# A change to a kernel

A Trainium2 kernel in raw Bass. Each change is traced through the code before it is run; then its result is given, and at the end why.

## The inputs

From the reference program:

~~~python
kernel_name = 'mk_adaln_ffn_d2_seqx_r4_dd6d52'
~~~

The reference program's inputs, by name, type and shape:

~~~text
x: float32 [128, 64, 1024]
cond_128: float32 [128, 128]
fside_S_0: float32 [64]
L0_cond_W0: float32 [128, 128]
L0_cond_b0: float32 [128]
L0_cond_W1: float32 [128, 128]
L0_cond_b1: float32 [128]
L0_cond_W2: float32 [128, 8]
L0_cond_b2: float32 [8]
L0_cond_weight: float32 [8, 64, 64, 1]
L0_cond_bias_k: float32 [8, 64]
L0_ffn_A: float32 [1024, 128]
L0_ffn_B: float32 [1024, 128]
L0_ffn_bias: float32 [1024]
L1_cond_weight: float32 [64, 16, 9]
L1_cond_c_weight: float32 [64, 128]
L1_ffn_W_up: float32 [1024, 1024]
L1_ffn_gate_w: float32 [4, 1024]
L1_ffn_expert_bias: float32 [4]
L1_ffn_lora_A: float32 [4, 8, 1024]
L1_ffn_lora_B: float32 [4, 1024, 8]
~~~

## The kernel

This version passes the check below. Parts that the changes do not touch are left out, as marked.

~~~python
import concourse.bass as bass
from concourse import mybir
from contextlib import ExitStack
NB = 128
C = 64
L = 1024
RK = 128
E = 4
R = 8
NG = 4
NS = 32
NT = 64
CW = 292
HW = 384
XR = 6
BLK = [("A11", "c", 0), ("A11", "s", 0), ("A12", "c", 1), ("S2", "s", 1), ("A12", "s", 2), ("S1", "s", 3),
       ("S3", "c", 0), ("S3", "s", 4), ("A22", "c", 1), ("A22", "s", 5), ("S4", "s", 6)]
NBK = 11
WO = [0, 2, 1, 3, 4, 5, 6]
def adaln_ffn(nc, xT, xP, mlp, wkx, Bd, Ad, biasP, ccT, fsX, Td, Wcd, Wsd, Ld, ebias, out):
    fp32 = mybir.dt.float32
    f32r = mybir.dt.float32r
    ALU = mybir.AluOpType
    ACT = mybir.ActivationFunctionType
    AX = mybir.AxisListType
    agbD = nc.dram_tensor("agb_scratch", (NB, C), fp32, kind="Internal").ap()
    aggD = nc.dram_tensor("agg_scratch", (NB, C, C), fp32, kind="Internal").ap()
    ctx = ExitStack()
    with ctx:
        place = {"": (nc.sbuf_base + 31) // 32 * 32}
        def sb(name, shape, dt=fp32):
            size = 4
            for n in shape[1:]:
                size *= n
            place[name] = place[""]
            place[""] += (size + 31) // 32 * 32
            assert place[""] <= nc.sbuf_usable_end, (name, place[""], nc.sbuf_usable_end)
            return nc.alloc_sbuf_tensor_at(name, shape, dt, offset=place[name])
        def over(name, base, shape, start=0, dt=fp32):
            return nc.alloc_sbuf_tensor_at(name, shape, dt, offset=place[base] + 4 * start)
        Wsh = sb("Wsh", [128, 7, 4, HW], f32r)
# ... lines 42 to 58 left out
        agg = sb("agg", [128, 2, 128])
        cbX = sb("cbX", [128, NG, NB])
        csB = sb("csB", [128, 1])
        fsB = sb("fsB", [128, NG])
        ebb = sb("ebb", [128, E])
        wts = sb("wts", [128, E])
        low = sb("low", [128, 1])
        xTh = sb("xTh", [128, 4, 256], f32r)
        xTl = sb("xTl", [128, 4, 256], f32r)
        xTr = over("xTr", "xTl", [128, 4, 256])
        u = sb("u", [128, 256])
        agb = sb("agb", [128, 256])
        v = over("v", "u", [128, 256])
# ... lines 72 to 78 left out
        yh = sb("yh", [128, 7, 4, 128], f32r)
# ... lines 80 to 88 left out
        M = [ctx.enter_context(nc.psum_tensor(f"M{i}", [128, 512], fp32)) for i in range(3)]
        G = ctx.enter_context(nc.psum_tensor("G", [128, 512], fp32))
        H = ctx.enter_context(nc.psum_tensor("H", [128, 512], fp32))
        F = [ctx.enter_context(nc.psum_tensor(f"F{i}", [128, 512], fp32)) for i in range(3)]
# ... lines 93 to 103 left out
        att = small[:, 672:680]
        atn = small[:, 680:688]
        nmx = small[:, 688:689]
        ssum = small[:, 689:690]
        rs = small[:, 690:691]
        ccs = small[:, 704:768]
        agbs = small[:, 768:832]
        ats = over("ats", "Xh", [128, 24], 1024)
        atsT = over("atsT", "Xh", [24, 128], 1056, f32r)
        wkr = over("wkr", "yh", [24, C * C + C])
        wks = over("wks", "yh", [24, C * C + C], 0, f32r)
        stage = over("stage", "x1", [128, C * C], 2 * 8 * 129)
        ccX = over("ccX", "yl", [128, NG, 8, 16], 1088)
        onesr = over("onesr", "yl", [128, 128], 1600, f32r)
        Xr2 = over("Xr2", "yl", [128, 8, 129], 1728)
        BW = 4 * HW
        xTh2 = over("xTh2", "Wsh", [128, 4, 256], 0, f32r)
        xTl2 = over("xTl2", "Wsh", [128, 4, 256], BW, f32r)
        xTr2 = over("xTr2", "Wsh", [128, 4, 256], BW)
        xTr3 = over("xTr3", "Wsh", [128, 4, 256], 2 * BW)
        xTr4 = over("xTr4", "Wsh", [128, 4, 256], 3 * BW)
        Xh2 = over("Xh2", "Wsh", [128, 3, 8, 64], 4 * BW, f32r)
        Xl2 = over("Xl2", "Wsh", [128, 3, 8, 64], 5 * BW, f32r)
        Xd2 = over("Xd2", "Wsh", [128, 3, 8, 64], 5 * BW)
        y0 = over("y0", "Wsh", [128, 2, 4, 128], 6 * BW)
        wkh = over("wkh", "Wsh", [24, C * C + C], 4 * BW, f32r)
        Lr = over("Lr", "Wsl", [96, L], 5 * BW)
        def sem(name):
            return ctx.enter_context(nc.semaphore(name))
        g_con, g_wk, g_cc = (sem(n) for n in ("g_con", "g_wk", "g_cc"))
        d_mlp, d_wk, d_b, d_a, d_bi, d_cc, d_fs, d_t, d_l, d_eb = (
            sem(n) for n in ("d_mlp", "d_wk", "d_b", "d_a", "d_bi", "d_cc", "d_fs", "d_t", "d_l", "d_eb"))
        d_wc = [sem(f"d_wc{k}") for k in range(2)]
        d_w11, d_w12, d_w22, d_w21 = (sem(n) for n in ("d_w11", "d_w12", "d_w22", "d_w21"))
        d_z, d_z01, d_z10, d_z11, d_abw, d_gw, d_gw2, d_ag, d_gg = (
            sem(n) for n in ("d_z", "d_z01", "d_z10", "d_z11", "d_abw", "d_gw", "d_gw2", "d_ag", "d_gg"))
        d_x = [sem(f"d_x{j}") for j in range(XR)]
        d_st = [sem(f"d_st{j}") for j in range(XR)]
        d_rx = [sem(f"d_rx{q}") for q in range(2)]
        p_mlp, p_ag, p_agb, p_cs, p_cb = (sem(n) for n in ("p_mlp", "p_ag", "p_agb", "p_cs", "p_cb"))
        p_u, p_tu, p_v, p_o, p_p, p_c, p_m, p_zt, p_dl = (sem(n) for n in ("p_u", "p_tu", "p_v", "p_o", "p_p", "p_c", "p_m", "p_zt", "p_dl"))
        a_mlp, a_wk, a_b, a_ag, a_a, a_t, a_l, a_wc, a_w = (sem(n) for n in ("a_mlp", "a_wk", "a_b", "a_ag", "a_a", "a_t", "a_l", "a_wc", "a_w"))
        a_txh, a_u, a_tu, a_vh, a_xr, a_xs, a_bi, a_pc, a_yh, a_cp, a_zt = (
            sem(n) for n in ("a_txh", "a_u", "a_tu", "a_vh", "a_xr", "a_xs", "a_bi", "a_pc", "a_yh", "a_cp", "a_zt"))
        v_mlp, v_wk, v_ag, v_agb, v_b, v_cs, v_a, v_t, v_cb, v_l, v_wc, v_tt, v_w = (
            sem(n) for n in ("v_mlp", "v_wk", "v_ag", "v_agb", "v_b", "v_cs", "v_a", "v_t", "v_cb", "v_l", "v_wc", "v_tt", "v_w"))
        v_txl, v_v, v_vl, v_x1, v_d, v_xr, v_xs, v_ty, v_s, v_yl, v_ux, v_z, v_f = (
            sem(n) for n in ("v_txl", "v_v", "v_vl", "v_x1", "v_d", "v_xr", "v_xs", "v_ty", "v_s", "v_yl", "v_ux", "v_z", "v_f"))
        AGB = (M[0], M[1], M[2], G, H, F[0], F[1], M[0])
        def wkc(j):
            return slice(1024 * j, 1024 * j + (1024 if j < 3 else 1088))
        def bankA(s):
            return M[s % 2]
        def bankB(s):
            return M[1 - s % 2]
        def obank(s, i):
            if s == 0:
                return (F[0], F[1], M[0], M[1])[i]
            if s == 1:
                return (H, M[1], F[0], F[1])[i]
            return F[i % 2]
        def pbank(s, g):
            if s == 0:
                return G if g == 1 else M[2]
            return M[2] if g < 2 else G
        def slot(s, name):
            pb, pc_ = (2, 4) if s % 2 == 0 else (4, 2)
            return {"A11": 0, "A12": 1, "S3": pb, "A22": pb + 1, "S1": pc_, "S2": pc_ + 1, "S4": 6}[name]
        def Yr(s, name):
            return yr[:, slot(s, name)]
        def yA(s):
            return y0[:, 0:2] if s == 0 else yr[:, 0:2]
        def xsrc(s, h):
            if s == 0:
                return (xTr, xTr2)[h]
            if s == 1:
                return (xTr3, xTr4)[h]
            return xTr
        def xh(s, h):
            return xTh2 if s < 2 and h == 1 else xTh
        def xl(s, h):
            return xTl2 if s < 2 and h == 1 else xTl
        def raw(s, q):
            return Xr2 if s == 0 and q == 1 else Xr
        def XH(s, q):
            return Xh2 if s == 0 and q == 1 else Xh
        def XL(s, q):
            return Xl2 if s == 0 and q == 1 else Xl
        def XD(s, q):
            return Xd2 if s == 0 and q == 1 else Xd
        def x1_half(s, i):
            o = x1[:, (2 * s + i // 2) % XR]
            return o[:, 0:4, 1:129] if i % 2 == 0 else o[:, 4:8, 0:128]
        def x1_part(t, c):
            o = x1[:, t % XR]
            if c == 1:
                return o.rearrange("p r a -> p (r a)")[:, 388:644]
            return o[:, 0:3, 1:129] if c == 0 else o[:, 5:8, 0:128]
        block = ctx.enter_context(nc.Block())
        @block.sync
        def _(sp):
            def load_xT(s, h):
                if s >= NS:
                    return
                if s == 0:
                    sp.dma_start(xsrc(0, h)[:, :, :], xT[0, :, 4 * h:4 * h + 4, :]).then_inc((d_z, d_z01)[h], 16)
                    return
                if s == 1:
                    sp.dma_start(xsrc(1, h)[:, :, :], xT[1, :, 4 * h:4 * h + 4, :]).then_inc((d_z10, d_z11)[h], 16)
                    return
                if s == 2 and h == 0:
                    sp.wait_ge(p_u, 3)
                else:
                    sp.wait_ge(p_u, 2 * s + h)
                sp.dma_start(xTr[:, :, :], xT[s, :, 4 * h:4 * h + 4, :]).then_inc(d_z, 16)
            def load_x(t):
                if t >= NT:
                    return
                if t >= XR:
                    sp.wait_ge(d_st[t % XR], 16 * (t // XR))
                sp.dma_start(x1[:, t % XR], xP[t]).then_inc(d_x[t % XR], 16)
            def load_agb(s):
                if s >= NS:
                    return
                sp.wait_ge(v_v, s)
                if s == 1:
                    sp.wait_ge(d_abw, 16)
                src = agbD[4 * s:4 * s + 4, :].rearrange("(a b) o -> a (b o)", a=1).broadcast_to([128, 256])
                sp.dma_start(agb[:, :], src).then_inc(d_ag, 16)
            def load_agg(s):
                if s >= NS:
                    return
                sp.wait_ge(p_v, s)
                if s == 2:
                    sp.wait_ge(d_gw, 16)
                    sp.wait_ge(d_gw2, 16)
                for h in range(2):
                    src = aggD[4 * s + h:4 * s + 4:2, :, :].rearrange("t i o -> i t o")
                    sp.dma_start(agg[64 * h:64 * h + 64, :, 64 * h:64 * h + 64], src).then_inc(d_gg, 16)
            def rx0():
                sp.wait_ge(v_x1, 2)
                for b in range(4):
                    sp.dma_start(raw(0, 0)[:, b, :], x1[16 * b:16 * b + 16, 0, :, :]).then_inc(d_rx[0], 16)
            def load_agg1(b):
                sp.wait_ge(p_v, 1)
                h, t = b % 2, b // 2
                sp.dma_start(agg[64 * h:64 * h + 64, t, 64 * h:64 * h + 64],
                             stage[4 + b:5 + b, :].rearrange("p (i o) -> p i o", i=C)).then_inc(d_gg, 16)
            def w12():
                sp.dma_start(Wsr[:, 3], Wsd[1]).then_inc(d_w12, 16)
            def w22():
                sp.dma_start(Wsr[:, 6], Wsd[3]).then_inc(d_w22, 16)
            def x0():
                sp.wait_ge(v_ag, 2)
                sp.wait_ge(a_ag, 6)
                load_x(0)
            def agg_out():
                sp.wait_ge(v_ag, 2)
                sp.wait_ge(a_ag, 6)
                w = 2 * 8 * 129
                sp.dma_start(aggD.rearrange("n i o -> n (i o)")[:, 0:w], stage[:, 0:w]).then_inc(d_gw, 16)
                sp.dma_start(aggD.rearrange("n i o -> n (i o)")[:, w:C * C], stage[:, w:C * C]).then_inc(d_gw2, 16)
            def load_x2(t):
                sp.wait_ge(d_gw if t < 4 else d_gw2, 16)
                sp.wait_ge(d_gg, 128)
                load_x(t)
# ... lines 270 to 281 left out
            def store(t):
                s, q = t // 2, t % 2
                sp.wait_ge(v_f, 6 * s + (6 if q == 0 else 5))
                sp.dma_start(out[t], x1[:, t % XR]).then_inc(d_st[t % XR], 16)
            def last_store(t, r0, r1, n):
                sp.wait_ge(v_f, 6 * (NS - 1) + n)
                sp.dma_start(out[t][:, r0:r1, :], x1[:, t % XR, r0:r1, :]).then_inc(d_st[t % XR], 16)
            sp.dma_start(pack, mlp).then_inc(d_mlp, 16)
            sp.dma_start(wkr[:, :], wkx).then_inc(d_wk, 16)
            load_xT(0, 0)
            load_xT(0, 1)
            sp.dma_start(Br[:, :, :], Bd).then_inc(d_b, 16)
            sp.dma_start(ccs, ccT).then_inc(d_cc, 16)
            sp.dma_start(fsB[:, :], fsX).then_inc(d_fs, 16)
            sp.dma_start(ebb[:, :], ebias.rearrange("(a n) -> a n", a=1).broadcast_to([128, E])).then_inc(d_eb, 16)
            sp.dma_start(Ar[:, :, :], Ad).then_inc(d_a, 16)
            sp.dma_start(Tr[:, :, 0:2, :], Td).then_inc(d_t, 16)
            sp.dma_start(biasb[:, :], biasP.rearrange("(o n) -> o n", o=1).broadcast_to([128, L])).then_inc(d_bi, 16)
            for k in range(2):
                sp.dma_start(Wcr[:, 4 * k:4 * k + 4, :], Wcd[:, 4 * k:4 * k + 4, :]).then_inc(d_wc[k], 16)
# ... lines 302 to 345 left out
            last_store(NT - 2, 5, 8, 6)
            for j in range(XR):
                sp.wait_ge(d_st[j], 16 * ((NT - 1 - j) // XR + (2 if j in ((NT - 1) % XR, (NT - 2) % XR) else 1)))
        @block.gpsimd
        def _(pool):
            pool.memset(ident[:, :], 0.0).then_inc(g_con, 1)
            pool.memset(low[:, :], 1.0).then_inc(g_con, 1)
            pool.wait_ge(g_con, 1)
            pool.affine_select(out=ident[:, :], in_=ident[:, :], compare_op=ALU.not_equal,
                               fill=1.0, base=0, pattern=[[-1, 128]], channel_multiplier=1).then_inc(g_con, 1)
            pool.wait_ge(g_con, 2)
            pool.affine_select(out=low[:, 0:1], in_=low[:, 0:1], compare_op=ALU.is_ge, fill=0.0, base=-16,
                               pattern=[[0, 1]], channel_multiplier=1).then_inc(g_con, 1)
            pool.memset(agg[:, :, :], 0.0).then_inc(g_con, 1)
            pool.wait_ge(d_wk, 16)
            pool.tensor_copy(wkh[:, wkc(0)], wkr[:, wkc(0)]).then_inc(g_wk, 1)
            pool.tensor_copy(wkh[:, wkc(1)], wkr[:, wkc(1)]).then_inc(g_wk, 1)
            pool.memset(onesr[:, :].bitcast(fp32), 1.0).then_inc(g_con, 1)
            for i in range(E):
                pool.memset(wts[:, i:i + 1], float(E - i)).then_inc(g_con, 1)
            pool.wait_ge(d_cc, 16)
            pool.tensor_copy(ccX[:, :, :, :], ccs.rearrange("p (g c) -> p g c", g=NG).unsqueeze(2).broadcast_to([128, NG, 8, 16])).then_inc(g_cc, 1)
        @block.scalar
        def _(act):
            def copy(dst, src):
                return act.activation(dst, src, ACT.Copy)
            def txh(s, h):
                if s >= NS:
                    return
                if s == 0:
                    act.wait_ge((d_z, d_z01)[h], 16)
                elif s == 1:
                    act.wait_ge((d_z10, d_z11)[h], 16)
                    act.wait_ge(p_u, h + 1)
                else:
                    act.wait_ge(d_z, 16 * (2 * (s - 2) + h + 2))
                copy(xh(s, h)[:, :, :], xsrc(s, h)[:, :, :]).then_inc(a_txh, 1)
            def ut(s):
                if s >= NS:
                    return
                act.wait_ge(p_u, 2 * s + 2)
                if s > 0:
                    act.wait_ge(v_vl, s)
                copy(u[:, :], F[2][:, 0:256]).then_inc(a_u, 1)
            def tuu(s):
                if s >= NS:
                    return
                act.wait_ge(p_tu, s + 1)
                copy(u[:, :], F[2][:, 0:256]).then_inc(a_tu, 1)
            def vhi(s):
                if s >= NS:
                    return
                act.wait_ge(v_v, s + 1)
                copy(vh[:, :, :, :, :].rearrange("p q g b n -> p b (q g) n"),
                     v[:, :].rearrange("p (b g n) -> p b g n", b=4, g=4)).then_inc(a_vh, 1)
            def bias(s, i):
                if s >= NS:
                    return
                if s == 0:
# ... lines 405 to 408 left out
                    else:
                        act.wait_ge(a_ag, i + 4)
                elif s == 1:
                    if i == 0:
                        act.wait_ge(a_ag, 3)
                    elif i == 1:
                        act.wait_ge(v_x1, 4)
# ... lines 416 to 419 left out
                else:
                    act.wait_ge(v_x1, 4 * s + i - 1)
                copy(obank(s, i)[:, :], biasb[:, 512 * (i % 2):512 * (i % 2) + 512]).then_inc(a_bi, 1)
            def xs(s, q):
                if s >= NS:
                    return
                act.wait_ge(v_d, 2 * s + q + 1)
                copy(XH(s, q)[:, 2], raw(s, q)[:, :, 1:128:2])
                copy(XH(s, q)[:, 0:2], XD(s, q)[:, 0:2]).then_inc(a_xs, 1)
            def xsr(s, q=1):
                if s >= NS:
                    return
                act.wait_ge(d_rx[q], 128 * (s + 1))
                if s > 0:
                    act.wait_ge(p_c, 4 * s + 2)
                copy(XH(s, q)[:, 2], raw(s, q)[:, :, 1:128:2]).then_inc(a_xr, 1)
            def xsd(s, q=1):
                if s >= NS:
                    return
                act.wait_ge(v_d, 2 * s + q + 1)
                copy(XH(s, q)[:, 0:2], XD(s, q)[:, 0:2]).then_inc(a_xs, 1)
            def pc(s, g):
                if s >= NS:
# ... lines 443 to 465 left out
            def hA(s):
                if s >= NS:
                    return
                act.wait_ge(v_ty, 4 * s + 2)
                copy(yh[:, 0:2], yA(s)).then_inc(a_yh, 1)
            def hB(s):
                if s >= NS:
                    return
                act.wait_ge(v_s, 4 * s + 2)
                j = slot(s, "S3")
                copy(yh[:, j:j + 2], yr[:, j:j + 2]).then_inc(a_yh, 1)
            def hC(s):
                if s >= NS:
                    return
                act.wait_ge(v_s, 4 * s + 3)
                j = slot(s, "S1")
                copy(yh[:, j:j + 2], yr[:, j:j + 2]).then_inc(a_yh, 1)
            def h4(s):
                act.wait_ge(v_s, 4 * s + 4)
                copy(yh[:, 6], yr[:, 6]).then_inc(a_yh, 1)
            def cpGH(s):
                act.wait_ge(p_m, NBK * s + 1)
                if s == 0:
                    act.wait_ge(v_x1, 5)
                else:
                    act.wait_ge(v_f, 6 * (s - 1) + 4)
                copy(H[:, 0:CW], G[:, 0:CW]).then_inc(a_cp, 1)
            def cpAB(s):
                act.wait_ge(p_m, NBK * s + 2)
                if s == 0:
                    act.wait_ge(v_x1, 6)
                else:
                    act.wait_ge(v_f, 6 * (s - 1) + 3)
                copy(bankB(s)[:, 0:HW], bankA(s)[:, 0:HW]).then_inc(a_cp, 1)
            def cpCD(s):
                act.wait_ge(p_m, NBK * s + 8)
                act.wait_ge(v_f, 6 * s + 1)
                copy(bankA(s)[:, 0:HW], M[2][:, 0:HW]).then_inc(a_cp, 1)
            def zt(t):
                act.wait_ge(p_zt, t + 1)
                copy(zst[:, :], (M[2] if t % 2 == 0 else G)[0:96, 0:128]).then_inc(a_zt, 1)
            def evac(c):
                act.wait_ge(p_ag, c + 1)
                copy(stage[:, 512 * c:512 * c + 512], AGB[c][:, :]).then_inc(a_ag, 1)
            def wc(k):
                act.wait_ge(d_wc[k], 16)
                copy(Wch[:, 4 * k:4 * k + 4, :], Wcr[:, 4 * k:4 * k + 4, :]).then_inc(a_wc, 1)
            def w(n):
                j = WO[n]
# ... lines 515 to 532 left out
                if j == 6:
                    act.wait_ge(d_w22, 16)
                    act.wait_ge(v_s, 4)
                    act.wait_ge(v_yl, 2)
                copy(Wsh[:, j], Wsr[:, j]).then_inc(a_w, 1)
            def rx0():
                act.wait_ge(v_x1, 2)
                for b in range(4):
                    act.dma_start(raw(0, 0)[:, 4 + b, :], x1[64 + 16 * b:80 + 16 * b, 0, :, :]).then_inc(d_rx[0], 16)
            def gg(b):
                act.wait_ge(v_ag, 2)
                act.wait_ge(a_ag, 6)
                act.wait_ge(g_con, 5)
                h, t = b % 2, b // 2
                act.dma_start(agg[64 * h:64 * h + 64, t, 64 * h:64 * h + 64],
                              stage[b:b + 1, :].rearrange("p (i o) -> p i o", i=C)).then_inc(d_gg, 16)
            def rx_last():
                act.wait_ge(v_xs, 2 * NS - 1)
                for b in range(2, 4):
                    act.dma_start(raw(NS - 1, 1)[:, 4 + b, :], x1[64 + 16 * b:80 + 16 * b, (2 * NS - 1) % XR, :, :]).then_inc(d_rx[1], 16)
            def ah():
                act.wait_ge(d_a, 16)
                copy(Ah[:, :, :], Ar[:, :, :]).then_inc(a_a, 1)
            def w11():
                act.dma_start(Wsr[:, 0], Wsd[0]).then_inc(d_w11, 16)
            def w21():
                act.dma_start(Wsr[:, 2], Wsd[2]).then_inc(d_w21, 16)
            def lora():
                act.dma_start(Lr[:, :], Ld).then_inc(d_l, 16)
            def agb_out():
                act.wait_ge(v_agb, 1)
                act.dma_start(agbD, agbs).then_inc(d_abw, 16)
            def th():
                act.wait_ge(v_t, 1)
                copy(Th[:, :, :, :], Tr[:, :, :, :]).then_inc(a_t, 1)
            def xsr0():
                act.wait_ge(p_cb, 1)
                act.wait_ge(d_abw, 16)
                xsr(0, 0)
            def lh():
                act.wait_ge(d_l, 16)
                copy(Ls[:, :], Lr[:, :]).then_inc(a_l, 1)
            act.wait_ge(p_mlp, 1)
            act.activation(h1, F[2][:, 0:128], ACT.Gelu, bias=b0s).then_inc(a_mlp, 1)
            act.wait_ge(p_mlp, 2)
            act.activation(h2, F[2][:, 128:256], ACT.Gelu, bias=b1s).then_inc(a_mlp, 1)
            act.wait_ge(v_mlp, 2)
            act.activation(atn, att, ACT.Exp, bias=nmx, accum_out=ssum).then_inc(a_mlp, 1)
            act.wait_ge(d_wk, 16)
            copy(wkh[:, wkc(2)], wkr[:, wkc(2)]).then_inc(a_wk, 1)
            copy(wkh[:, wkc(3)], wkr[:, wkc(3)]).then_inc(a_wk, 1)
            act.wait_ge(d_b, 16)
            copy(Bh[:, :, :], Br[:, :, :]).then_inc(a_b, 1)
            txh(0, 0)
            txh(0, 1)
            evac(0)
            evac(2)
# ... lines 590 to 710 left out
        def _(dve):
            def txl(s, h):
                if s >= NS:
                    return
                dve.wait_ge(a_txh, 2 * s + h + 1)
                dve.tensor_tensor(xl(s, h)[:, :, :], xsrc(s, h)[:, :, :], xh(s, h)[:, :, :].bitcast(fp32), ALU.subtract).then_inc(v_txl, 1)
# ... lines 717 to 728 left out
            def vlo(s):
                if s >= NS:
                    return
                dve.wait_ge(a_vh, s + 1)
                dve.tensor_tensor(vl[:, :, :, :, :].rearrange("p q g b n -> p b (q g) n"),
                                  v[:, :].rearrange("p (b g n) -> p b g n", b=4, g=4),
                                  vh[:, :, :, :, :].bitcast(fp32).rearrange("p q g b n -> p b (q g) n"),
                                  ALU.subtract).then_inc(v_vl, 1)
            def addx(s, i):
                if s >= NS:
                    return
                if i % 2 == 0:
                    t = 2 * s + i // 2
                    dve.wait_ge(d_x[t % XR], 16 * (t // XR + 1))
                dve.wait_ge(p_o, 4 * s + i + 1)
                dst = x1_half(s, i)
                dve.tensor_tensor(dst, obank(s, i)[:, :].rearrange("p (c a) -> p c a", c=4), dst, ALU.add).then_inc(v_x1, 1)
            def xd(s, q):
                if s >= NS:
                    return
                dve.wait_ge(d_rx[q], 128 * (s + 1))
                if s == 1 and q == 0:
                    dve.wait_ge(p_c, 2)
                elif s > 0:
                    dve.wait_ge(p_c, 4 * s + 2 * q)
                x_, d_ = raw(s, q), XD(s, q)
                dve.tensor_tensor(d_[:, 0], x_[:, :, 0:128:2], x_[:, :, 1:128:2], ALU.subtract)
                dve.tensor_tensor(d_[:, 1], x_[:, :, 2:129:2], x_[:, :, 1:128:2], ALU.subtract).then_inc(v_d, 1)
            def xd1(s):
                if s >= NS:
                    return
                dve.wait_ge(d_rx[1], 128 * (s + 1))
                dve.wait_ge(p_c, 4 * s + 2)
                x_ = raw(s, 1)
                dve.tensor_tensor(XD(s, 1)[:, 0], x_[:, :, 0:128:2], x_[:, :, 1:128:2], ALU.subtract)
            def xd2(s):
                if s >= NS:
                    return
                x_ = raw(s, 1)
                dve.tensor_tensor(XD(s, 1)[:, 1], x_[:, :, 2:129:2], x_[:, :, 1:128:2], ALU.subtract).then_inc(v_d, 1)
            def xs(s, q):
                if s >= NS:
                    return
                dve.wait_ge(a_xs, 2 * s + q + 1)
                l_, h_, d_ = XL(s, q), XH(s, q), XD(s, q)
                dve.tensor_tensor(l_[:, 2], raw(s, q)[:, :, 1:128:2], h_[:, 2].bitcast(fp32), ALU.subtract)
                dve.tensor_tensor(l_[:, 0:2], d_[:, 0:2], h_[:, 0:2].bitcast(fp32), ALU.subtract).then_inc(v_xs, 1)
            def xlr(q):
                dve.wait_ge(a_xr, q + 1)
                dve.tensor_tensor(XL(0, q)[:, 2], raw(0, q)[:, :, 1:128:2], XH(0, q)[:, 2].bitcast(fp32), ALU.subtract).then_inc(v_xr, 1)
            def xld(q):
                dve.wait_ge(a_xs, q + 1)
                dve.tensor_tensor(XL(0, q)[:, 0:2], XD(0, q)[:, 0:2], XH(0, q)[:, 0:2].bitcast(fp32), ALU.subtract).then_inc(v_xs, 1)
# ... lines 782 to 796 left out
            def S1(s):
                if s >= NS:
                    return
                dve.wait_ge(v_ty, 4 * s + 4)
                if s > 0:
                    dve.wait_ge(p_m, NBK * (s - 1) + 8)
                dve.tensor_tensor(Yr(s, "S1"), Yr(s, "S3"), Yr(s, "A22"), ALU.add).then_inc(v_s, 1)
            def S3(s):
                if s >= NS:
                    return
                dve.wait_ge(v_s, 4 * s + 1)
                dve.tensor_tensor(Yr(s, "S3"), Yr(s, "S3"), yA(s)[:, 0], ALU.subtract).then_inc(v_s, 1)
            def S2(s):
                if s >= NS:
                    return
                dve.wait_ge(v_s, 4 * s + 2)
                if s > 0:
                    dve.wait_ge(p_m, NBK * (s - 1) + 10)
                dve.tensor_tensor(Yr(s, "S2"), Yr(s, "A22"), Yr(s, "S3"), ALU.add).then_inc(v_s, 1)
            def S4(s):
                dve.wait_ge(v_s, 4 * s + 3)
                if s > 0:
                    dve.wait_ge(p_m, NBK * (s - 1) + 11)
                dve.tensor_tensor(Yr(s, "S4"), yA(s)[:, 1], Yr(s, "S2"), ALU.subtract).then_inc(v_s, 1)
            def lA(s):
                dve.wait_ge(a_yh, 1)
                dve.tensor_tensor(yl[:, 0:2], yA(s), yh[:, 0:2].bitcast(fp32), ALU.subtract).then_inc(v_yl, 2)
            def l11(s):
                if s >= NS:
                    return
                dve.wait_ge(a_yh, 4 * s + 1)
                dve.wait_ge(v_s, 4 * s + 2)
                dve.tensor_tensor(yl[:, 0], yr[:, 0], yh[:, 0].bitcast(fp32), ALU.subtract).then_inc(v_yl, 1)
            def l12(s):
                dve.wait_ge(v_s, 4 * s + 4)
                dve.tensor_tensor(yl[:, 1], yr[:, 1], yh[:, 1].bitcast(fp32), ALU.subtract).then_inc(v_yl, 1)
            def lC(s):
                j = slot(s, "S1")
                dve.wait_ge(a_yh, 4 * s + 3)
                dve.wait_ge(v_s, 4 * s + 4)
                dve.tensor_tensor(yl[:, j:j + 2], yr[:, j:j + 2], yh[:, j:j + 2].bitcast(fp32), ALU.subtract).then_inc(v_yl, 1)
            def lB(s):
                j = slot(s, "S3")
                dve.wait_ge(a_yh, 4 * s + 2)
                dve.wait_ge(v_s, 4 * s + 3)
                dve.tensor_tensor(yl[:, j:j + 2], yr[:, j:j + 2], yh[:, j:j + 2].bitcast(fp32), ALU.subtract).then_inc(v_yl, 1)
            def l4(s):
                dve.wait_ge(a_yh, 4 * s + 4)
                dve.tensor_tensor(yl[:, 6], yr[:, 6], yh[:, 6].bitcast(fp32), ALU.subtract).then_inc(v_yl, 1)
            def addU(s):
                dve.wait_ge(p_m, NBK * s + (5 if s == 0 else 4))
                dst = x1_part(2 * s + 1, 0)
                dve.tensor_tensor(dst, bankB(s)[:, 0:HW].rearrange("p (c a) -> p c a", c=3), dst, ALU.add).then_inc(v_ux, 1)
            def addV(s):
                dve.wait_ge(p_m, NBK * s + 6)
                dst = x1_part(2 * s + 1, 2)
                dve.tensor_tensor(dst, bankB(s)[:, 0:HW].rearrange("p (c a) -> p c a", c=3), dst, ALU.add).then_inc(v_ux, 1)
            def zc(t):
                zz = zs[:, :].rearrange("p (t n) -> p t n", t=3)
                zb = G if t % 2 == 0 else H
                dve.wait_ge(p_m, NBK * (t // 2) + (3 if t % 2 == 0 else 9))
                dve.tensor_tensor(lg[:, :], zb[:, 0:4], ebb[:, :], ALU.add).then_inc(v_z, 1)
                dve.wait_ge(v_z, 7 * t + 1)
                dve.reduce_max(mx[:, :], lg[:, :], AX.X).then_inc(v_z, 1)
                dve.wait_ge(v_z, 7 * t + 2)
                dve.scalar_tensor_tensor(out=sc[:, :], in0=lg[:, :], scalar=mx[:, 0:1], in1=wts[:, :],
                                         op0=ALU.is_equal, op1=ALU.mult).then_inc(v_z, 1)
                dve.wait_ge(v_z, 7 * t + 3)
                dve.reduce_max(m2[:, :], sc[:, :], AX.X).then_inc(v_z, 1)
                dve.wait_ge(v_z, 7 * t + 4)
                dve.scalar_tensor_tensor(out=zm[:, :].rearrange("p (e r) -> p e r", e=E),
                                         in0=sc[:, :].unsqueeze(2).broadcast_to([128, E, R]), scalar=m2[:, 0:1],
                                         in1=zb[:, E:E + E * R].rearrange("p (e r) -> p e r", e=E),
                                         op0=ALU.is_equal, op1=ALU.mult).then_inc(v_z, 1)
                dve.wait_ge(v_z, 7 * t + 5)
                if t > 0:
                    dve.wait_ge(p_zt, t)
                dve.tensor_copy(zz[:, 0::2, :].bitcast(f32r), zm[:, :].unsqueeze(1).broadcast_to([128, 2, 32])).then_inc(v_z, 1)
                dve.wait_ge(v_z, 7 * t + 6)
                dve.tensor_tensor(zz[:, 1, :].bitcast(f32r), zm[:, :], zz[:, 0, :], ALU.subtract).then_inc(v_z, 1)
            def f11(s):
                dve.wait_ge(p_dl, 6 * s + 1)
                dst = x1_part(2 * s, 0)
                dve.tensor_tensor(dst, bankA(s)[:, 0:HW].rearrange("p (c a) -> p c a", c=3), dst, ALU.add).then_inc(v_f, 1)
            def fG(s):
                dve.wait_ge(p_dl, 6 * s + 2)
                dst = x1_part(2 * s, 1)
                dve.tensor_tensor(dst, G[:, 36:CW], dst, ALU.add).then_inc(v_f, 1)
            def f22(s):
                dve.wait_ge(p_dl, 6 * s + 4)
                dve.wait_ge(v_ux, 2 * s + 2)
                dst = x1_part(2 * s + 1, 2)
                dve.tensor_tensor(dst, bankA(s)[:, 0:HW].rearrange("p (c a) -> p c a", c=3), dst, ALU.add).then_inc(v_f, 1)
            def fH(s):
                dve.wait_ge(p_dl, 6 * s + 5)
                dst = x1_part(2 * s + 1, 1)
                dve.tensor_tensor(dst, H[:, 36:CW], dst, ALU.add).then_inc(v_f, 1)
            def f21(s):
                dve.wait_ge(p_dl, 6 * s + 6)
                dst = x1_part(2 * s + 1, 0)
                dve.tensor_tensor(dst, M[2][:, 0:HW].rearrange("p (c a) -> p c a", c=3), dst, ALU.add).then_inc(v_f, 1)
            def f12(s):
                dve.wait_ge(p_m, NBK * s + 11)
                dst = x1_part(2 * s, 2)
                dve.tensor_tensor(dst, bankB(s)[:, 0:HW].rearrange("p (c a) -> p c a", c=3), dst, ALU.add).then_inc(v_f, 1)
            def evac(c):
                dve.wait_ge(p_ag, c + 1)
                dve.tensor_copy(stage[:, 512 * c:512 * c + 512], AGB[c][:, :]).then_inc(v_ag, 1)
            def wc(k):
                dve.wait_ge(a_wc, k + 1)
                dve.tensor_tensor(Wcl[:, 4 * k:4 * k + 4, :], Wcr[:, 4 * k:4 * k + 4, :], Wch[:, 4 * k:4 * k + 4, :].bitcast(fp32),
                                  ALU.subtract).then_inc(v_wc, 1)
            def w(n):
                j = WO[n]
                dve.wait_ge(a_w, n + 1)
                if j in (0, 2, 6):
                    dve.wait_ge(v_tt, {0: 2, 2: 4, 6: 3}[j])
                if j in (1, 3):
                    dve.wait_ge(v_tt, {1: 4, 3: 3}[j])
                dve.tensor_tensor(Wsl[:, j], Wsr[:, j], Wsh[:, j].bitcast(fp32), ALU.subtract).then_inc(v_w, 1)
            def blo():
                dve.wait_ge(a_b, 1)
                dve.tensor_tensor(Bl[:, :, :], Br[:, :, :], Bh[:, :, :].bitcast(fp32), ALU.subtract).then_inc(v_b, 1)
            def alo():
                dve.wait_ge(a_a, 1)
                dve.tensor_tensor(Al[:, :, :], Ar[:, :, :], Ah[:, :, :].bitcast(fp32), ALU.subtract).then_inc(v_a, 1)
            def agb_small():
                dve.wait_ge(p_agb, 2)
                dve.tensor_copy(agbs, G[:, 0:64]).then_inc(v_agb, 1)
            def agb_first():
                dve.wait_ge(p_agb, 2)
                dve.tensor_copy(agb[:, :], F[2][:, 256:512]).then_inc(v_agb, 1)
            def tsum():
                dve.wait_ge(d_t, 16)
                dve.tensor_tensor(Tr[:, :, 2, :], Tr[:, :, 0, :], Tr[:, :, 1, :], ALU.add).then_inc(v_t, 1)
            def tlo():
                dve.wait_ge(a_t, 1)
                dve.tensor_tensor(Tl[:, :, :, :], Tr[:, :, :, :], Th[:, :, :, :].bitcast(fp32), ALU.subtract).then_inc(v_t, 1)
            def csb():
                dve.wait_ge(p_cs, 1)
                dve.tensor_copy(csB[:, :], M[2][:, 64:65]).then_inc(v_cs, 1)
            def cb(g):
                dve.wait_ge(d_fs, 16)
                dve.wait_ge(p_cb, 1)
                dve.tensor_scalar(cbX[:, g, :], G[:, 128 * g:128 * g + 128], fsB[:, g:g + 1], None, ALU.add).then_inc(v_cb, 1)
            def t3():
                dve.wait_ge(d_w12, 16)
                dve.wait_ge(d_w22, 16)
                dve.tensor_tensor(Wsr[:, 4], Wsr[:, 3], Wsr[:, 6], ALU.subtract).then_inc(v_tt, 1)
            def t1():
                dve.wait_ge(d_w12, 16)
                dve.wait_ge(d_w11, 16)
                dve.tensor_tensor(Wsr[:, 3], Wsr[:, 3], Wsr[:, 0], ALU.subtract).then_inc(v_tt, 1)
            def t2():
                dve.wait_ge(v_tt, 2)
                dve.tensor_tensor(Wsr[:, 1], Wsr[:, 6], Wsr[:, 3], ALU.subtract).then_inc(v_tt, 1)
            def t4():
                dve.wait_ge(d_w21, 16)
                dve.wait_ge(v_tt, 3)
                dve.wait_ge(v_l, 1)
                dve.tensor_tensor(Wsr[:, 5], Wsr[:, 2], Wsr[:, 1], ALU.subtract).then_inc(v_tt, 1)
            def llo():
                dve.wait_ge(a_l, 1)
                dve.tensor_tensor(Ls[64:96, :], Lr[64:96, :], Ls[64:96, :].bitcast(fp32), ALU.subtract).then_inc(v_l, 1)
            def zc0():
                dve.wait_ge(d_eb, 16)
                zc(0)
            dve.wait_ge(p_mlp, 3)
            dve.tensor_tensor(att, F[2][:, 384:392], b2s, ALU.add).then_inc(v_mlp, 1)
            dve.wait_ge(v_mlp, 1)
            dve.tensor_reduce(nmx, att, AX.X, ALU.max, negate=True).then_inc(v_mlp, 1)
            dve.wait_ge(a_mlp, 3)
            dve.reciprocal(rs, ssum).then_inc(v_mlp, 1)
            dve.wait_ge(v_mlp, 3)
            dve.tensor_scalar(att, atn, rs, None, ALU.mult).then_inc(v_mlp, 1)
            dve.wait_ge(v_mlp, 4)
            dve.tensor_copy(ats[:, 16:24].bitcast(f32r), att).then_inc(v_mlp, 1)
            dve.wait_ge(v_mlp, 5)
            dve.tensor_tensor(ats[:, 8:16].bitcast(f32r), ats[:, 16:24], att, ALU.subtract).then_inc(v_mlp, 1)
            dve.tensor_scalar(ats[:, 0:8].bitcast(f32r), ats[:, 16:24], -1.0, None, ALU.mult).then_inc(v_mlp, 1)
            dve.wait_ge(g_con, 4)
            for j in range(4):
                if j < 2:
                    dve.wait_ge(g_wk, j + 1)
                else:
                    dve.wait_ge(a_wk, j - 1)
                dve.scalar_tensor_tensor(out=wks[:, wkc(j)], in0=wkr[:, wkc(j)], scalar=low[0:24, 0:1], in1=wkh[:, wkc(j)].bitcast(fp32),
                                         op0=ALU.mult, op1=ALU.subtract).then_inc(v_wk, 1)
                if j == 0:
                    dve.wait_ge(p_mlp, 4)
                    dve.tensor_copy(atsT[:, :], M[0][0:24, 0:128]).then_inc(v_mlp, 1)
            evac(1)
            evac(3)
            blo()
            txl(0, 0)
            agb_small()
            agb_first()
# ... lines 994 to 1128 left out
        def _(pe):
# ... lines 1130 to 1144 left out
            def unit_tu(s):
                if s >= NS:
                    return
                pe.wait_ge(a_u, s + 1)
                pe.transpose(F[2][:, 0:128], u[:, 0:128], ident[:, :])
                pe.transpose(F[2][:, 128:256], u[:, 128:256], ident[:, :]).then_inc(p_tu, 1)
            def unit_v(s):
                if s >= NS:
                    return
                pe.wait_ge(a_tu, s + 1)
                pe.wait_ge(d_gg, 32 * s + 64 + 32 * min(s, 1))
                pe.matmul(F[2][:, 0:128], u[:, 0:128], agg[:, 0, :], start=True, stop=True)
                pe.matmul(F[2][:, 128:256], u[:, 128:256], agg[:, 1, :], start=True, stop=True).then_inc(p_v, 1)
# ... lines 1158 to 1294 left out
                    dst = (bankA(s) if c == 0 else bankB(s))[:, 0:HW]
                else:
                    dst = (M[2] if c == 0 else bankA(s))[:, 0:HW]
                lo, hi = ((0, 384), (384, 640), (640, 1024))[c]
                pe.matmul(dst, zst[:, :], Ls[:, lo:hi], start=False, stop=True, skip_group_check=True).then_inc(p_dl, 1)
            def agg_(c):
                pe.wait_ge(v_wk, c // 2 + 1)
                if c == 0:
                    pe.wait_ge(v_mlp, 8)
                if c == 7:
                    pe.wait_ge(a_ag, 1)
                pe.matmul(AGB[c][:, :], atsT[:, :], wks[:, 512 * c:512 * c + 512], start=True, stop=True).then_inc(p_ag, 1)
            def bsum():
                pe.wait_ge(a_ag, 2)
                pe.wait_ge(a_b, 1)
                pe.wait_ge(g_con, 6)
                for c in range(8):
                    pe.matmul(M[2][:, 64:66], Bh[:, c, :], onesr[:, 0:2], start=c == 0, stop=False)
                pe.wait_ge(v_b, 1)
                for c in range(8):
                    last = pe.matmul(M[2][:, 64:66], Bl[:, c, :], onesr[:, 0:2], start=False, stop=c == 7)
                last.then_inc(p_cs, 1)
            def agb_small():
                pe.wait_ge(v_ag, 2)
                pe.matmul(G[:, 0:64], atsT[:, :], wks[:, 4096:4160], start=True, stop=True).then_inc(p_agb, 1)
            def agb_first():
                for b in range(4):
                    last = pe.matmul(F[2][:, 256 + 64 * b:320 + 64 * b], atsT[:, b:b + 1].broadcast_to([24, 128]), wks[:, 4096:4160],
                                     start=True, stop=True)
                last.then_inc(p_agb, 1)
            def cond():
                pe.wait_ge(v_agb, 1)
                pe.wait_ge(g_cc, 1)
                for g in range(NG):
                    last = pe.matmul(G[:, 128 * g:128 * g + 128], ccX[:, g].rearrange("p o c -> p (o c)"), condT, start=True, stop=True)
                last.then_inc(p_cb, 1)
            pe.wait_ge(d_mlp, 16)
            pe.matmul(F[2][:, 0:128], W0s, condT, start=True, stop=True).then_inc(p_mlp, 1)
            pe.wait_ge(a_mlp, 1)
            pe.matmul(F[2][:, 128:256], W1s, h1, start=True, stop=True).then_inc(p_mlp, 1)
            pe.wait_ge(a_mlp, 2)
            pe.matmul(F[2][:, 384:392], h2, W2s, start=True, stop=True).then_inc(p_mlp, 1)
            pe.wait_ge(g_con, 3)
            pe.wait_ge(v_mlp, 7)
            pe.transpose(M[0][0:24, 0:128], ats[:, :], ident[:, :]).then_inc(p_mlp, 1)
            for c in range(8):
                agg_(c)
            agb_small()
            agb_first()
            bsum()
# ... lines 1345 to 1486 left out
_INS = ['x', 'cond_128', 'fside_S_0', 'L0_cond_W0', 'L0_cond_b0', 'L0_cond_W1', 'L0_cond_b1', 'L0_cond_W2', 'L0_cond_b2',
        'L0_cond_weight', 'L0_cond_bias_k', 'L0_ffn_A', 'L0_ffn_B', 'L0_ffn_bias', 'L1_cond_weight', 'L1_cond_c_weight',
        'L1_ffn_W_up', 'L1_ffn_gate_w', 'L1_ffn_expert_bias', 'L1_ffn_lora_A', 'L1_ffn_lora_B']
def laid_out(np, x, cond, fside, W0, b0, W1, b1, W2, b2, wk, bias_k, A, B, fbias, cw, ccw, Wup, gate, ebias, loA, loB):
# ... lines 1491 to 1495 left out
    xP[:, :, 0:4, 1:129] = xt[:, :, 0:4]
    xP[:, :, 4:8, 0:128] = xt[:, :, 4:8]
    biasP = fbias[pos.reshape(-1)]
    condT = cond.T
    mlp = np.concatenate([condT, W0, W1, W2, np.broadcast_to(b2[None, :], (128, 8)), b0[:, None], b1[:, None]], axis=1)
    wkx = np.concatenate([wk.reshape(8, C, C).transpose(0, 2, 1).reshape(8, C * C), bias_k], axis=1)
    wkx = np.concatenate([wkx, wkx, wkx], axis=0)
    Bd = B.reshape(8, 128, RK).transpose(1, 0, 2)
    Ad = A[pos].transpose(2, 0, 1)
    fsX = np.tile(fside.reshape(NG, 16).T, (8, 1))
    Td = np.zeros((16, 8, NG, 2, 8, 16), np.float32)
    for r in range(8):
        for o in range(8):
# ... lines 1509 to 1520 left out
def kernel(**inputs):
# ... lines 1522 to 1527 left out
    for name, a in laid_out(_np, *[_np.asarray(inputs[n]) for n in _INS]).items():
        a = _np.ascontiguousarray(a)
        arrays[f"in_{name}_dram"] = a
        args.append(nc.dram_tensor(f"in_{name}_dram", a.shape, _mybir.dt.from_np(a.dtype), kind="ExternalInput").ap())
    o = nc.dram_tensor("out_0_dram", (NT, 128, 8, 129), _mybir.dt.float32, kind="ExternalOutput").ap()
# ... lines 1533 to 1539 left out
~~~

## The check

Each version is built for the chip and then run in the instruction-level simulator with its race detector on. The run must end, and the outputs must be finite and agree with the reference within bounds. A version can fail by a data race, a semaphore race, a deadlock, NaN or inf, wrong values, a read of memory that it has not written, or a refusal by the build. The simulator fills memory that was never written with NaN and refuses most reads of bytes that still belong to an earlier tile.

## Change 1, to the kernel above

~~~diff
--- before.py
+++ after.py
@@ -17,6 +17,7 @@
        ("S3", "c", 0), ("S3", "s", 4), ("A22", "c", 1), ("A22", "s", 5), ("S4", "s", 6)]
 NBK = 11
 WO = [0, 2, 1, 3, 4, 5, 6]
+KW = 260
 def adaln_ffn(nc, xT, xP, mlp, wkx, Bd, Ad, biasP, ccT, fsX, Td, Wcd, Wsd, Ld, ebias, out):
     fp32 = mybir.dt.float32
     f32r = mybir.dt.float32r
@@ -62,7 +63,6 @@
         fsB = sb("fsB", [128, NG])
         ebb = sb("ebb", [128, E])
         wts = sb("wts", [128, E])
-        low = sb("low", [128, 1])
         xTh = sb("xTh", [128, 4, 256], f32r)
         xTl = sb("xTl", [128, 4, 256], f32r)
         xTr = over("xTr", "xTl", [128, 4, 256])
@@ -110,8 +110,8 @@
         agbs = small[:, 768:832]
         ats = over("ats", "Xh", [128, 24], 1024)
         atsT = over("atsT", "Xh", [24, 128], 1056, f32r)
-        wkr = over("wkr", "yh", [24, C * C + C])
         wks = over("wks", "yh", [24, C * C + C], 0, f32r)
+        wkd = over("wkd", "yh", [24, C * C + C])
         stage = over("stage", "x1", [128, C * C], 2 * 8 * 129)
         ccX = over("ccX", "yl", [128, NG, 8, 16], 1088)
         onesr = over("onesr", "yl", [128, 128], 1600, f32r)
@@ -126,13 +126,18 @@
         Xl2 = over("Xl2", "Wsh", [128, 3, 8, 64], 5 * BW, f32r)
         Xd2 = over("Xd2", "Wsh", [128, 3, 8, 64], 5 * BW)
         y0 = over("y0", "Wsh", [128, 2, 4, 128], 6 * BW)
-        wkh = over("wkh", "Wsh", [24, C * C + C], 4 * BW, f32r)
+        wkr = over("wkr", "Wsh", [128, KW], 4 * BW)
+        wkh = over("wkh", "Wsh", [128, KW], 4 * BW + 320, f32r)
+        wkl = over("wkl", "Wsh", [128, KW], 4 * BW + 640, f32r)
+        wkhd = over("wkhd", "Wsh", [128, KW], 4 * BW + 320)
+        wkld = over("wkld", "Wsh", [128, KW], 4 * BW + 640)
         Lr = over("Lr", "Wsl", [96, L], 5 * BW)
         def sem(name):
             return ctx.enter_context(nc.semaphore(name))
         g_con, g_wk, g_cc = (sem(n) for n in ("g_con", "g_wk", "g_cc"))
         d_mlp, d_wk, d_b, d_a, d_bi, d_cc, d_fs, d_t, d_l, d_eb = (
             sem(n) for n in ("d_mlp", "d_wk", "d_b", "d_a", "d_bi", "d_cc", "d_fs", "d_t", "d_l", "d_eb"))
+        d_wks = sem("d_wks")
         d_wc = [sem(f"d_wc{k}") for k in range(2)]
         d_w11, d_w12, d_w22, d_w21 = (sem(n) for n in ("d_w11", "d_w12", "d_w22", "d_w21"))
         d_z, d_z01, d_z10, d_z11, d_abw, d_gw, d_gw2, d_ag, d_gg = (
@@ -142,7 +147,7 @@
         d_rx = [sem(f"d_rx{q}") for q in range(2)]
         p_mlp, p_ag, p_agb, p_cs, p_cb = (sem(n) for n in ("p_mlp", "p_ag", "p_agb", "p_cs", "p_cb"))
         p_u, p_tu, p_v, p_o, p_p, p_c, p_m, p_zt, p_dl = (sem(n) for n in ("p_u", "p_tu", "p_v", "p_o", "p_p", "p_c", "p_m", "p_zt", "p_dl"))
-        a_mlp, a_wk, a_b, a_ag, a_a, a_t, a_l, a_wc, a_w = (sem(n) for n in ("a_mlp", "a_wk", "a_b", "a_ag", "a_a", "a_t", "a_l", "a_wc", "a_w"))
+        a_mlp, a_b, a_ag, a_a, a_t, a_l, a_wc, a_w = (sem(n) for n in ("a_mlp", "a_b", "a_ag", "a_a", "a_t", "a_l", "a_wc", "a_w"))
         a_txh, a_u, a_tu, a_vh, a_xr, a_xs, a_bi, a_pc, a_yh, a_cp, a_zt = (
             sem(n) for n in ("a_txh", "a_u", "a_tu", "a_vh", "a_xr", "a_xs", "a_bi", "a_pc", "a_yh", "a_cp", "a_zt"))
         v_mlp, v_wk, v_ag, v_agb, v_b, v_cs, v_a, v_t, v_cb, v_l, v_wc, v_tt, v_w = (
@@ -150,8 +155,6 @@
         v_txl, v_v, v_vl, v_x1, v_d, v_xr, v_xs, v_ty, v_s, v_yl, v_ux, v_z, v_f = (
             sem(n) for n in ("v_txl", "v_v", "v_vl", "v_x1", "v_d", "v_xr", "v_xs", "v_ty", "v_s", "v_yl", "v_ux", "v_z", "v_f"))
         AGB = (M[0], M[1], M[2], G, H, F[0], F[1], M[0])
-        def wkc(j):
-            return slice(1024 * j, 1024 * j + (1024 if j < 3 else 1088))
         def bankA(s):
             return M[s % 2]
         def bankB(s):
@@ -249,6 +252,9 @@
                 h, t = b % 2, b // 2
                 sp.dma_start(agg[64 * h:64 * h + 64, t, 64 * h:64 * h + 64],
                              stage[4 + b:5 + b, :].rearrange("p (i o) -> p i o", i=C)).then_inc(d_gg, 16)
+            def wk_rows(t, part, made):
+                sp.wait_ge(made, 1)
+                sp.dma_start(wkd[8 * t:8 * t + 8, :].rearrange("k (j n) -> k j n", j=16), part[:, :]).then_inc(d_wks, 16)
             def w12():
                 sp.dma_start(Wsr[:, 3], Wsd[1]).then_inc(d_w12, 16)
             def w22():
@@ -291,6 +297,9 @@
             load_xT(0, 0)
             load_xT(0, 1)
             sp.dma_start(Br[:, :, :], Bd).then_inc(d_b, 16)
+            wk_rows(0, wkhd, g_wk)
+            wk_rows(1, wkhd, g_wk)
+            wk_rows(2, wkld, v_wk)
             sp.dma_start(ccs, ccT).then_inc(d_cc, 16)
             sp.dma_start(fsB[:, :], fsX).then_inc(d_fs, 16)
             sp.dma_start(ebb[:, :], ebias.rearrange("(a n) -> a n", a=1).broadcast_to([128, E])).then_inc(d_eb, 16)
@@ -349,20 +358,15 @@
         @block.gpsimd
         def _(pool):
             pool.memset(ident[:, :], 0.0).then_inc(g_con, 1)
-            pool.memset(low[:, :], 1.0).then_inc(g_con, 1)
             pool.wait_ge(g_con, 1)
             pool.affine_select(out=ident[:, :], in_=ident[:, :], compare_op=ALU.not_equal,
                                fill=1.0, base=0, pattern=[[-1, 128]], channel_multiplier=1).then_inc(g_con, 1)
-            pool.wait_ge(g_con, 2)
-            pool.affine_select(out=low[:, 0:1], in_=low[:, 0:1], compare_op=ALU.is_ge, fill=0.0, base=-16,
-                               pattern=[[0, 1]], channel_multiplier=1).then_inc(g_con, 1)
             pool.memset(agg[:, :, :], 0.0).then_inc(g_con, 1)
-            pool.wait_ge(d_wk, 16)
-            pool.tensor_copy(wkh[:, wkc(0)], wkr[:, wkc(0)]).then_inc(g_wk, 1)
-            pool.tensor_copy(wkh[:, wkc(1)], wkr[:, wkc(1)]).then_inc(g_wk, 1)
             pool.memset(onesr[:, :].bitcast(fp32), 1.0).then_inc(g_con, 1)
             for i in range(E):
                 pool.memset(wts[:, i:i + 1], float(E - i)).then_inc(g_con, 1)
+            pool.wait_ge(d_wk, 16)
+            pool.tensor_copy(wkh[:, :], wkr[:, :]).then_inc(g_wk, 1)
             pool.wait_ge(d_cc, 16)
             pool.tensor_copy(ccX[:, :, :, :], ccs.rearrange("p (g c) -> p g c", g=NG).unsqueeze(2).broadcast_to([128, NG, 8, 16])).then_inc(g_cc, 1)
         @block.scalar
@@ -542,7 +546,7 @@
             def gg(b):
                 act.wait_ge(v_ag, 2)
                 act.wait_ge(a_ag, 6)
-                act.wait_ge(g_con, 5)
+                act.wait_ge(g_con, 3)
                 h, t = b % 2, b // 2
                 act.dma_start(agg[64 * h:64 * h + 64, t, 64 * h:64 * h + 64],
                               stage[b:b + 1, :].rearrange("p (i o) -> p i o", i=C)).then_inc(d_gg, 16)
@@ -578,9 +582,6 @@
             act.activation(h2, F[2][:, 128:256], ACT.Gelu, bias=b1s).then_inc(a_mlp, 1)
             act.wait_ge(v_mlp, 2)
             act.activation(atn, att, ACT.Exp, bias=nmx, accum_out=ssum).then_inc(a_mlp, 1)
-            act.wait_ge(d_wk, 16)
-            copy(wkh[:, wkc(2)], wkr[:, wkc(2)]).then_inc(a_wk, 1)
-            copy(wkh[:, wkc(3)], wkr[:, wkc(3)]).then_inc(a_wk, 1)
             act.wait_ge(d_b, 16)
             copy(Bh[:, :, :], Br[:, :, :]).then_inc(a_b, 1)
             txh(0, 0)
@@ -961,6 +962,8 @@
             def zc0():
                 dve.wait_ge(d_eb, 16)
                 zc(0)
+            dve.wait_ge(g_wk, 1)
+            dve.tensor_tensor(wkl[:, :], wkr[:, :], wkh[:, :].bitcast(fp32), ALU.subtract).then_inc(v_wk, 1)
             dve.wait_ge(p_mlp, 3)
             dve.tensor_tensor(att, F[2][:, 384:392], b2s, ALU.add).then_inc(v_mlp, 1)
             dve.wait_ge(v_mlp, 1)
@@ -968,23 +971,14 @@
             dve.wait_ge(a_mlp, 3)
             dve.reciprocal(rs, ssum).then_inc(v_mlp, 1)
             dve.wait_ge(v_mlp, 3)
-            dve.tensor_scalar(att, atn, rs, None, ALU.mult).then_inc(v_mlp, 1)
+            dve.tensor_tensor(att, atn, rs.broadcast_to([128, 8]), ALU.mult).then_inc(v_mlp, 1)
             dve.wait_ge(v_mlp, 4)
-            dve.tensor_copy(ats[:, 16:24].bitcast(f32r), att).then_inc(v_mlp, 1)
+            at3 = ats[:, :].rearrange("p (t k) -> p t k", t=3)
+            dve.tensor_copy(at3[:, 0::2, :].bitcast(f32r), att.unsqueeze(1).broadcast_to([128, 2, 8])).then_inc(v_mlp, 1)
             dve.wait_ge(v_mlp, 5)
-            dve.tensor_tensor(ats[:, 8:16].bitcast(f32r), ats[:, 16:24], att, ALU.subtract).then_inc(v_mlp, 1)
-            dve.tensor_scalar(ats[:, 0:8].bitcast(f32r), ats[:, 16:24], -1.0, None, ALU.mult).then_inc(v_mlp, 1)
-            dve.wait_ge(g_con, 4)
-            for j in range(4):
-                if j < 2:
-                    dve.wait_ge(g_wk, j + 1)
-                else:
-                    dve.wait_ge(a_wk, j - 1)
-                dve.scalar_tensor_tensor(out=wks[:, wkc(j)], in0=wkr[:, wkc(j)], scalar=low[0:24, 0:1], in1=wkh[:, wkc(j)].bitcast(fp32),
-                                         op0=ALU.mult, op1=ALU.subtract).then_inc(v_wk, 1)
-                if j == 0:
-                    dve.wait_ge(p_mlp, 4)
-                    dve.tensor_copy(atsT[:, :], M[0][0:24, 0:128]).then_inc(v_mlp, 1)
+            dve.tensor_tensor(at3[:, 1, :].bitcast(f32r), att, at3[:, 0, :], ALU.subtract).then_inc(v_mlp, 1)
+            dve.wait_ge(p_mlp, 4)
+            dve.tensor_copy(atsT[:, :], M[0][0:24, 0:128]).then_inc(v_mlp, 1)
             evac(1)
             evac(3)
             blo()
@@ -1298,16 +1292,16 @@
                 lo, hi = ((0, 384), (384, 640), (640, 1024))[c]
                 pe.matmul(dst, zst[:, :], Ls[:, lo:hi], start=False, stop=True, skip_group_check=True).then_inc(p_dl, 1)
             def agg_(c):
-                pe.wait_ge(v_wk, c // 2 + 1)
                 if c == 0:
-                    pe.wait_ge(v_mlp, 8)
+                    pe.wait_ge(d_wks, 48)
+                    pe.wait_ge(v_mlp, 7)
                 if c == 7:
                     pe.wait_ge(a_ag, 1)
                 pe.matmul(AGB[c][:, :], atsT[:, :], wks[:, 512 * c:512 * c + 512], start=True, stop=True).then_inc(p_ag, 1)
             def bsum():
                 pe.wait_ge(a_ag, 2)
                 pe.wait_ge(a_b, 1)
-                pe.wait_ge(g_con, 6)
+                pe.wait_ge(g_con, 4)
                 for c in range(8):
                     pe.matmul(M[2][:, 64:66], Bh[:, c, :], onesr[:, 0:2], start=c == 0, stop=False)
                 pe.wait_ge(v_b, 1)
@@ -1334,8 +1328,8 @@
             pe.matmul(F[2][:, 128:256], W1s, h1, start=True, stop=True).then_inc(p_mlp, 1)
             pe.wait_ge(a_mlp, 2)
             pe.matmul(F[2][:, 384:392], h2, W2s, start=True, stop=True).then_inc(p_mlp, 1)
-            pe.wait_ge(g_con, 3)
-            pe.wait_ge(v_mlp, 7)
+            pe.wait_ge(g_con, 2)
+            pe.wait_ge(v_mlp, 6)
             pe.transpose(M[0][0:24, 0:128], ats[:, :], ident[:, :]).then_inc(p_mlp, 1)
             for c in range(8):
                 agg_(c)
@@ -1499,7 +1493,7 @@
     condT = cond.T
     mlp = np.concatenate([condT, W0, W1, W2, np.broadcast_to(b2[None, :], (128, 8)), b0[:, None], b1[:, None]], axis=1)
     wkx = np.concatenate([wk.reshape(8, C, C).transpose(0, 2, 1).reshape(8, C * C), bias_k], axis=1)
-    wkx = np.concatenate([wkx, wkx, wkx], axis=0)
+    wkx = wkx.reshape(128, KW)
     Bd = B.reshape(8, 128, RK).transpose(1, 0, 2)
     Ad = A[pos].transpose(2, 0, 1)
     fsX = np.tile(fside.reshape(NG, 16).T, (8, 1))
~~~

### Trace

1. The hunks in order.
 - `KW = 260` is added; `low` goes, so later tiles move down 32 bytes.
 - `wkr` leaves `yh` for `Wsh`, shape [128, 260]; `wkd` (fp32) is laid on the bytes of `wks`; `wkh`, `wkl` and the fp32 names `wkhd`, `wkld` are laid on `Wsh`.
 - `d_wks` is new; `a_wk` and `wkc` go.
 - `wk_rows` is added and issued three times on the sync queue after `Br`.
 - Pool loses the two `low` instructions and one of the two `wkh` copies, and makes the remaining copy after `wts`. `gg` waits `g_con` 3.
 - Scalar loses `d_wk` and two copies.
 - Vector gains the `wkl` subtract first, has a new `ats` layout, and loses the `wks` loop.
 - PE waits change: `d_wks` 48, `v_mlp` 7, `g_con` 4, `g_con` 2, `v_mlp` 6.
 - The host reshapes `wkx` to (128, KW).

2. Layout of the weights. `wkx` is [8, 4160] and 4160 = 16·260, so row 16k+j of the reshape holds columns 260j to 260j+259 of k. `wkd[8 * t:8 * t + 8, :].rearrange("k (j n) -> k j n", j=16)` is [8, 16, 260], walked k, j, n; source partition 16k+j lands at partition 8t+k, offset 260j. First: partition 0 goes to (8t, 0). Middle: 37 = 16·2+5 goes to (8t+2, 1300). Last: 127 goes to (8t+7, 3900..4159). The destination takes its partition from dim 0 and its later dims stay in one row, as the Trainium skill demands of an SBUF operand and a DMA's SBUF side. Are unequal ranks accepted? `raw(0, 0)[:, b, :]` [128, 129] from `x1[16 * b:16 * b + 16, 0, :, :]` [16, 8, 129] already pairs [128, n] with a rank-3 side.

3. Is the algebra kept? Before, atsT rows were -h, -l, h against -W_h, -W_h, W_l. Now `at3[:, 0::2, :]` writes blocks 0 and 2 with h, and block 1 gets `att - at3[:, 0, :]`, which is l. Rows 0-7 and 8-15 of `wkd` are `wkhd`, rows 16-23 are `wkld`. The sum is h·W_h + l·W_h + h·W_l, with both signs flipped together. `wkl` is `wkr - wkh`, the residual. `agb_first` and `agb_small` use the same rows. The product is unchanged.

4. Bytes in `Wsh`. BW = 4·384 = 1536, so 4·BW = 6144. `wkr` holds 6144..6403, `wkh` 6464..6723, `wkl` 6784..7043: disjoint. `xTr4` ends at 4608+1024 = 5632. `Xh2` covers 6144..7679 and is written later. Can its Scalar writer overtake the third row DMA? That copy needs `d_rx[1]`, hence row loads of x1 that follow `v_x1`; x1 also holds `stage`, filled only after `p_ag`. `load_x(0)` itself waits `v_ag` 2 and `a_ag` 6, and PE's first `agg_` waits `d_wks` 48. So all three reads of `wkhd`/`wkld` have landed, and behind them the Pool and Vector reads of `wkr` and `wkh`.

5. Bytes in `yh`. `wkd` takes 4160 elements where `yh` has 3584, spilling 576 into what follows. Is a neighbour struck? `wks` and the old `wkr` had that very extent on the same 24 partitions, and `ccX` begins at 1088 of `yl`, `onesr` at 1600. The tiles between are left out. The write still precedes the same matmuls, and later `yh` writers still depend on them.

6. Does PE read bytes written under another name? `wks` is now written only through `wkd`. All 24 rows and 4160 columns are filled by t = 0, 1, 2, so nothing unwritten is read. The values are bit copies of f32r outputs of Pool and Vector. The DMA is fp32 to fp32, so no cast; the Trainium skill limits casting DMAs to GpSimd, and says a float32r destination always casts, which the fp32 names avoid. Would the builder object that an f32r operand was written by an fp32 instruction? `onesr[:, :].bitcast(fp32)` is written fp32 and read as f32r by `bsum`, a related precedent though not a DMA.

7. `d_wks`: three DMAs share one semaphore and could mix their partial increments. The only wait is 48 = 3·16, the full total, met only when all engines of all three are done.

8. `g_con` by hand: ident memset 1, ident select 2, agg memset 3, onesr 4, wts 5 to 8. Pool's wait 1 has only the ident memset before it. PE's transpose waits 2 (ident), `gg` waits 3 (agg zeroed), `bsum` waits 4 (onesr). Each hits its target. `load_agg1` waits `p_v` 1, behind `d_gg` 64 and so behind `gg`.

9. Removed Vector waits: `g_con` 4, `g_wk` 2, `a_wk` 1 and 2. Who now orders `wts` before `zc`? Not the removed `g_con` 4, which stood before the `wts` memsets. Pool's `ccX` copy follows `wts` and increments `g_cc`; `cond` waits `g_cc` 1, then `p_cb`, and Vector `cb` waits `p_cb` 1. The placement of `cb` before `zc` is in left-out lines, untouched.

10. `v_mlp` by hand: add 1, max 2, reciprocal 3, multiply 4, h copy 5, l 6, atsT 7. Every Vector read-after-write has its wait: `rs` behind 3, `att` behind 4, `at3` behind 5. PE transposes at 6, Vector copies atsT after `p_mlp` 4, and `agg_(0)` writes M[0] after 7, so the read of that bank is done. Scalar's wait of 2 is unchanged. `rs.broadcast_to([128, 8])` gives a step-0 input, like the other broadcasts here.

11. Deadlock? Pool needs only `d_wk`, issued second on sync. Vector's first instruction needs `g_wk` 1, sync's third row DMA needs `v_wk` 1, PE's mlp chain needs `d_mlp`. `ccs` is issued after the row DMAs, and Pool waits `d_cc` only after `g_wk`. No cycle. Scalar losing `d_wk` reaches `Bh` sooner, still behind `d_b`, and its PSUM evacuations still wait `p_ag`.

12. Weighing. No ordering or value fault follows. The riskiest new access is PE's read of `wks`, filled by DMA under `wkd`; `pe.wait_ge(d_wks, 48)` closes its timing. What is left is a builder objection to that aliasing, or an unseen wait on an old `g_con` count. The forecast is a pass.

Verdict before the run: it passes the check (chance of passing: 84 in 100).

### Result

The version read memory that it had not written, or went out of bounds.

~~~text
RuntimeError: Attempt to read data for sbuf tensor wkhd_117 (id: 74) accessed memory that's potentially conflicting with
  - wkh_115 (line 41, 
~~~

## Trying a fix

The message says that a read of `wkhd_117` (id 74) touches memory that conflicts with `wkh_115`; it is cut after line 41. Both tensors have shape [128, KW] at offset `4 * BW + 320`. Pool's `tensor_copy` writes these bytes as `wkh`, so they belong to that tensor. `wk_rows(0, wkhd, g_wk)` then reads them as `wkhd`, which wrote nothing. The wait for `g_wk` gives the order in time but not the ownership. The change set this off with its fp32 alias. `wkld` over `wkl` is the same slip, and so is `wks`, read by the matmuls after a DMA wrote `wkd`. A repair has to keep writer and reader on one tensor while the DMA sees fp32 on both sides. A `bitcast(fp32)` at the DMA supplies that for all three pairs.

~~~diff
--- before.py
+++ after.py
@@ -112,5 +112,4 @@
         atsT = over("atsT", "Xh", [24, 128], 1056, f32r)
         wks = over("wks", "yh", [24, C * C + C], 0, f32r)
-        wkd = over("wkd", "yh", [24, C * C + C])
         stage = over("stage", "x1", [128, C * C], 2 * 8 * 129)
         ccX = over("ccX", "yl", [128, NG, 8, 16], 1088)
@@ -130,6 +129,4 @@
         wkh = over("wkh", "Wsh", [128, KW], 4 * BW + 320, f32r)
         wkl = over("wkl", "Wsh", [128, KW], 4 * BW + 640, f32r)
-        wkhd = over("wkhd", "Wsh", [128, KW], 4 * BW + 320)
-        wkld = over("wkld", "Wsh", [128, KW], 4 * BW + 640)
         Lr = over("Lr", "Wsl", [96, L], 5 * BW)
         def sem(name):
@@ -255,5 +252,6 @@
             def wk_rows(t, part, made):
                 sp.wait_ge(made, 1)
-                sp.dma_start(wkd[8 * t:8 * t + 8, :].rearrange("k (j n) -> k j n", j=16), part[:, :]).then_inc(d_wks, 16)
+                sp.dma_start(wks[8 * t:8 * t + 8, :].bitcast(fp32).rearrange("k (j n) -> k j n", j=16),
+                             part[:, :].bitcast(fp32)).then_inc(d_wks, 16)
             def w12():
                 sp.dma_start(Wsr[:, 3], Wsd[1]).then_inc(d_w12, 16)
@@ -298,7 +296,7 @@
             load_xT(0, 1)
             sp.dma_start(Br[:, :, :], Bd).then_inc(d_b, 16)
-            wk_rows(0, wkhd, g_wk)
-            wk_rows(1, wkhd, g_wk)
-            wk_rows(2, wkld, v_wk)
+            wk_rows(0, wkh, g_wk)
+            wk_rows(1, wkh, g_wk)
+            wk_rows(2, wkl, v_wk)
             sp.dma_start(ccs, ccT).then_inc(d_cc, 16)
             sp.dma_start(fsB[:, :], fsX).then_inc(d_fs, 16)
~~~

Each of `wkh`, `wkl` and `wks` is now written and read under its own name, so the ownership conflict goes, for the later matmul reads too. Addresses, semaphore counts and waits stay as they were, and both DMA sides remain fp32, so no cast arises. The bitcast before a rearrange has the precedent of `vh`. The remaining risk is a build check on f32r matmul operands filled by an fp32 DMA, or a hidden fault in left-out lines; a pass is likely. Chance of passing: 82 in 100.

The patched version passed the check.

The run confirms that the build and the simulator accept one tensor per buffer with fp32 views at the DMA; the patched version was not run on a chip. The addresses, bytes and waits are those of the failing version, so the patch only quiets the check. It gives up nothing of the change. The `wkh`, `wkl` and `wks` hunks ran together, so the need for the latter two is not proven alone.

## Why change 1 failed

The rule comes from the check's text and this message: in the simulator, most reads, this DMA's among them, must go through the tensor that last wrote the bytes, and an equal address ordered by a semaphore does not replace that. Before the change, `wkr`, `wkh` and `wks` were each written and read under their own names.

On a chip the DMA would read the bytes that Pool wrote once the copy had completed; no harm follows from the aliasing.

The trace in hindsight. Step 6 went wrong. It asked whether PE reads bytes "written under another name", saw that "`wks` is now written only through `wkd`", and concluded that "nothing unwritten is read" because the addresses were filled. It assumed that ownership goes by address, while the declarations show separate tensors.

Its precedent also fails: `onesr[:, :].bitcast(fp32)` is a view of the one tensor `onesr`, not a second tensor. The passing kernel printed the safe form there, and the patched version uses it.

The step put its question only to the destination name. Steps 3 and 4 took `wkhd` and `wkld` to hold what is written as `wkh` and `wkl`, and no step asked who writes `wkhd` under that name. Step 12 named the aliasing of `wks` as the riskiest access, let the semaphore wait close its timing, and expected of the aliasing itself no more than "a builder objection", not a refused read in the simulator.

The row map of step 2, the counts of `g_con` and `v_mlp` and the total of 48 stand.

To carry over. When a change gives bytes a second tensor name, to alter the dtype or for any other reason, check for each read that the same tensor was the last to write those bytes; a semaphore and an equal offset do not satisfy this simulator, while a `.bitcast` view of the written tensor does.
